# A change to a kernel

A Trainium2 kernel in Tile. Each change is traced through the code before it is run; then its result is given, and at the end why.

## The inputs

From the reference program:

~~~python
kernel_name = 'mk_gnn_preln_d1_gnn_r8_d8cb73'
_drawn_inputs = setup_inputs
def setup_inputs(seed: int=0):
    np.random.seed(seed)
    _w = jnp.asarray
    def _rec_inputs():
        import jax
        import jax.numpy as jnp
        _gk = jax.random.key(seed)
        x = -0.0001006 + 1 * jax.random.normal(jax.random.fold_in(_gk, 1), (12500, 48), jnp.float32)
        src = jax.random.randint(jax.random.fold_in(_gk, 2), (400000,), 0, 12500, jnp.int32)
        dst = jnp.minimum((12500 * jax.random.uniform(jax.random.fold_in(_gk, 3), (400000,)) ** 2.0).astype(jnp.int32), 99999)
        _o = jnp.argsort(dst, stable=True)
        src = src[_o]
        dst = dst[_o]
        edge_attr_32 = 0.000189758 + 1.00013 * jax.random.normal(jax.random.fold_in(_gk, 11), (400000, 32), jnp.float32)
        return (x, src, dst, edge_attr_32)
    x, src, dst, edge_attr_32 = _rec_inputs()
    def _L0_gnn_setup():
        import jax, jax.numpy as jnp
        import numpy as np
        N_NODES = 12500
        key = jax.random.key(seed)
        k1, k2, k3, k4, k5, k6 = jax.random.split(key, 6)
        node_dim, edge_dim, hidden = (48, 32, 128)
        E = 200000
        x = jax.random.normal(k1, (N_NODES, node_dim), dtype=jnp.float32)
        edge_index = jax.random.randint(k2, (2, E), 0, N_NODES, dtype=jnp.int64)
        edge_attr = jax.random.normal(k3, (E, edge_dim), dtype=jnp.float32)
        in_dim = 2 * node_dim + edge_dim
        s1 = 1.0 / np.sqrt(in_dim)
        s2 = 1.0 / np.sqrt(hidden)
        W1 = jax.random.uniform(k4, (in_dim, hidden), minval=-s1, maxval=s1, dtype=jnp.float32)
        b1 = jax.random.uniform(k5, (hidden,), minval=-s1, maxval=s1, dtype=jnp.float32)
        W2 = jax.random.uniform(k6, (hidden, node_dim), minval=-s2, maxval=s2, dtype=jnp.float32)
        b2 = jnp.zeros((node_dim,), dtype=jnp.float32)
        return {'x': x, 'edge_index': edge_index, 'edge_attr': edge_attr, 'W1': W1, 'b1': b1, 'W2': W2, 'b2': b2}
    _L0_gnn_all = _L0_gnn_setup()
    _L0_gnn_in = {k: v for k, v in _L0_gnn_all.items() if k in ('W1', 'b1', 'W2', 'b2')}
    del _L0_gnn_all
    return {'x': x, 'src': src, 'dst': dst, 'edge_attr_32': edge_attr_32, 'L0_gnn_W1': _L0_gnn_in['W1'], 'L0_gnn_b1': _L0_gnn_in['b1'], 'L0_gnn_W2': _L0_gnn_in['W2'], 'L0_gnn_b2': _L0_gnn_in['b2']}
def setup_inputs(seed=0):
    import zlib
    import numpy as np
    out = dict(_drawn_inputs(seed))
    spreads = {'L0_gnn_b2': (0.0, 0.1)}
    factors = {}
    for name, (base, spread) in spreads.items():
        noise = np.random.default_rng([zlib.crc32(name.encode()), seed]).standard_normal(out[name].shape)
        drawn = base * np.exp(spread * noise) if base else spread * noise
        out[name] = jnp.asarray(drawn.astype(out[name].dtype))
    for name, factor in factors.items():
        out[name] = (out[name] * factor).astype(out[name].dtype)
    return out
~~~

## The kernel

This version passes the check below. Parts that the changes do not touch are left out, as marked.

~~~python
from contextlib import ExitStack
import concourse.bass as bass
import concourse.tile as tile
from concourse import mybir
from concourse.masks import make_identity
from concourse._compat import with_exitstack
F32 = mybir.dt.float32
I32 = mybir.dt.int32
AF = mybir.ActivationFunctionType
ALU = mybir.AluOpType
AX = mybir.AxisListType
PSUM = bass.MemoryType.PSUM
DRAM = bass.MemoryType.DRAM
P = 128
N, D, DE, HID, E = 12500, 48, 32, 128, 400000
NR = 98
NPAD = P * NR
ROWS = 99 * P
NT = E // P
T = 8
CE = T * P
NCH = (NT + T - 1) // T
W = 80
GQ = 12
OFF = -(NCH - 3) % GQ
L = 1024
FAR = L - W
END_L = 4 * W
MID = FAR / 2
BLK = 512
STORE = 2
NOUT = NPAD + L
PIECES = 8
PIECE = NOUT // PIECES
FIRST = 8 * T
HALF = (W - 1) / 2
K = W + DE
I16 = mybir.dt.int16
U8 = mybir.dt.uint8
COLS = 1
ROWS0 = 1
END = NT // T
PARTS = (
    (True, 0, 24, 1), (True, 24, 18, 28), (True, 42, 12, 48),
    (False, 54, 28, 60), (False, 82, 32, 88),
)
PART = sum(n for _, _, n, _ in PARTS)
BASE = 120
RPART = 14
BT0 = 16512
SEG0 = 123424
SEG_SIZE = 8 * L
SEG, NEXT, SEG2 = 135, 136, 137
PLACE0 = 138
WIDTH = 140
SLOTS = (NCH + 2 + P - 1) // P
MOST = 32
def tiles_of(first, part):
    n = (END - first) * part // P
    return [first + (P * (j + 1) + part - 1) // part - 1 for j in range(n)]
BYCOLS = tiles_of(COLS, PART)
BYROWS = tiles_of(ROWS0, RPART)
EPS = 1e-5
G = 5
GTPI = 125
GNIT = NT // GTPI
GNACC = 4
def node_tables(nc, tc, keep, bt, x, ident, w1, b1, tab_a, tab_b, loads, most, check, rest):
    slices = [(0, 8), (8, 16), (24, 20), (44, 20), (64, 20), (84, 14)]
    ns = len(slices)
    x_v = x.rearrange("(p r) d -> p r d", p=P)
    tb_v = tab_b[:NPAD, :].rearrange("(p r) h -> p r h", p=P)
    ta_v = tab_a[:NPAD, :].rearrange("(p r) h -> p r h", p=P)
    with ExitStack() as es:
        node = es.enter_context(tc.tile_pool(name="node", bufs=3))
        ps_t = es.enter_context(tc.tile_pool(name="ps_t", bufs=3, space=PSUM))
        ps_n = es.enter_context(tc.tile_pool(name="ps_n", bufs=3, space=PSUM))
        ps_s = es.enter_context(tc.tile_pool(name="ps_s", bufs=1, space=PSUM))
        es.enter_context(tc.manual_schedule())
        eps = keep.tile([P, 1], F32, name="eps")
        nc.vector.memset(eps, EPS)
        wb = keep.tile([2 * D, 2, HID], F32, name="wb")
        wa = keep.tile([2 * D + 1, 2, HID], F32, name="wa")
        nc.vector.memset(wb, 0.0)
        nc.vector.memset(wa, 0.0)
        xs = []
        for j, (r0, rb) in enumerate(slices):
            t = keep.tile([P, rb, D], F32, name=f"xs{j}")
            nc.sync.dma_start(t, x_v[:, r0 : r0 + rb, :])
            xs.append(t)
        for k in range(2):
            nc.scalar.dma_start(wb[k * D : (k + 1) * D, k, :], w1[D : 2 * D, :])
        for k in range(2):
            nc.scalar.dma_start(wa[k * D : (k + 1) * D, k, :], w1[:D, :])
            nc.scalar.dma_start(wa[2 * D :, k, :], b1.rearrange("(o h) -> o h", o=1))
        first = keep.tile([P, 1], F32, name="first")
        nc.scalar.activation(first, eps, AF.Sqrt)
        hts = []
        for j, (r0, rb) in enumerate(slices):
            ht = keep.tile([2 * D + 1, rb // 2, P], F32, name=f"ht{j}")
            nc.gpsimd.memset(ht[2 * D :, :, :], 1.0)
            hts.append(ht)
        loads()
        each = ps_s.tile([P, 2, NR], F32, name="each")
        total, rstd = each[:, 0, :], each[:, 1, :]
        sqs = {}
        def centre(j):
            r0, rb = slices[j]
            h = xs[j]
            of = total[:, r0 : r0 + rb]
            nc.vector.tensor_reduce(of, h, AX.X, ALU.add)
            nc.vector.scalar_tensor_tensor(
                h, of.unsqueeze(2).to_broadcast([P, rb, D]), -1.0 / D, h,
                op0=ALU.mult, op1=ALU.add,
            )
            sqs[j] = node.tile([P, rb, D], F32, name="sq")
            nc.scalar.activation(sqs[j], h, AF.Square)
        def scale(j):
            r0, rb = slices[j]
            h = xs[j]
            of = rstd[:, r0 : r0 + rb]
            var = node.tile([P, rb], F32, name="var")
            nc.vector.tensor_reduce(var, sqs.pop(j), AX.X, ALU.add)
            std = node.tile([P, rb], F32, name="std")
            nc.scalar.activation(std, var, AF.Sqrt, bias=eps, scale=1.0 / D)
            nc.vector.reciprocal(of, std)
            nc.vector.tensor_mul(h, h, of.unsqueeze(2).to_broadcast([P, rb, D]))
        def turn(j):
            rb = slices[j][1]
            h = xs[j]
            for g in range(0, rb // 2, 4):
                n = min(4, rb // 2 - g)
                p_t = ps_t.tile([2 * D, 4, P], F32, name="p_t")
                for q in range(n):
                    nc.tensor.transpose(
                        p_t[:, q, :],
                        h[:, 2 * (g + q) : 2 * (g + q) + 2, :].rearrange("p r d -> p (r d)"),
                        ident,
                    )
                nc.scalar.activation(hts[j][: 2 * D, g : g + n, :], p_t[:, :n, :], AF.Relu)
        def table(j, wt, tv, dve):
            r0, rb = slices[j]
            rows = wt.shape[0]
            t = node.tile([P, rb, HID], F32, name="tab")
            for g in range(0, rb // 2, 2):
                n = min(2, rb // 2 - g)
                p_n = ps_n.tile([P, 2, 2 * HID], F32, name="p_n")
                for q in range(n):
                    nc.tensor.matmul(
                        p_n[:, q, :], hts[j][:rows, g + q, :],
                        wt.rearrange("k a h -> k (a h)"), start=True, stop=True,
                    )
                to = t[:, 2 * g : 2 * (g + n), :].rearrange("p r h -> p (r h)")
                of = p_n[:, :n, :].rearrange("p q h -> p (q h)")
                if dve and g % 4:
                    nc.vector.tensor_copy(to, of)
                else:
                    nc.scalar.copy(to, of)
            nc.sync.dma_start(tv[:, r0 : r0 + rb, :], t)
        def turned(j):
            r0, rb = slices[j]
            bt_v = bt.rearrange("h (p r) -> h p r", r=NR)
            for g in range(0, rb // 2, 4):
                n = min(4, rb // 2 - g)
                for k in range(2):
                    p_n = ps_n.tile([P, 2, 2 * HID], F32, name="p_n")
                    of = p_n.rearrange("h a b -> h (a b)")[:, : n * P]
                    nc.tensor.matmul(
                        of, wb[:, k, :],
                        hts[j][: 2 * D, g : g + n, :].rearrange("k q p -> k (q p)"),
                        start=True, stop=True,
                    )
                    r = r0 + 2 * g + k
                    to = bt_v[:, :, r : r + 2 * n - 1 : 2].rearrange("h p q -> h q p")
                    of = of.rearrange("h (q p) -> h q p", p=P)
                    if k:
                        nc.vector.tensor_copy(to, of)
                    else:
                        nc.scalar.copy(to, of)
        for i in range(ns + 3):
            if i < ns:
                centre(i)
            if 0 <= i - 1 < ns:
                scale(i - 1)
            if 0 <= i - 2 < ns:
                turn(i - 2)
            if i == ns + 1:
                most()
            if i == ns + 2:
                check()
            if 0 <= i - 3 < ns:
                table(i - 3, wb, tb_v, i >= ns)
        for j in range(ns):
            turned(j)
        for j in range(ns):
            table(j, wa, ta_v, True)
        rest()
def windows(nc, tc, gp, bt, ident, idx, x_t, tab_a, tab_b, dst, edge_t, w1, w2s, b2s, out_t):
    srci, rel, bw, wrow, last, degs = idx
    with ExitStack() as es:
        seg = es.enter_context(tc.tile_pool(name="segs", bufs=1))
        segs = [seg.tile([P, 2, L], F32, name=f"seg{k}") for k in range(2)]
        one = es.enter_context(tc.tile_pool(name="wone", bufs=1))
        ld = es.enter_context(tc.tile_pool(name="ld", bufs=3))
        gtp = es.enter_context(tc.tile_pool(name="gtp", bufs=3))
        wp = es.enter_context(tc.tile_pool(name="wp", bufs=3))
        ps_p = es.enter_context(tc.tile_pool(name="ps_p", bufs=2, space=PSUM))
        ps_g = es.enter_context(tc.tile_pool(name="ps_g", bufs=2, space=PSUM))
        ps_f = es.enter_context(tc.tile_pool(name="ps_f", bufs=1, space=PSUM))
        xp = es.enter_context(tc.tile_pool(name="xp", bufs=2))
        ps_w = es.enter_context(tc.tile_pool(name="ps_w", bufs=1, space=PSUM))
        wnum = ps_w.tile([P, W], F32, name="wnum")
        nc.vector.tensor_scalar_add(wnum, wrow, -HALF)
        bt8 = bt.bitcast(U8)
        for _, _, n, at in PARTS:
            nc.vector.tensor_scalar(
                last[:, :, at : at + n], last[:, :, at : at + n], 4, BT0,
                op0=ALU.mult, op1=ALU.add,
            )
        rows_at = slice(BASE, BASE + 1 + RPART)
# ... lines 221 to 238 left out
        for k in range(3):
            rhs = one.tile([P, HID], F32, name=f"rhs{k}")
# ... lines 241 to 245 left out
        def group(c):
            return divmod(c + OFF, GQ)
        def begin(g):
            return max(0, g * GQ - OFF)
        def numbers(c, at, n, engine):
            got = []
            for k in range(0, n, MOST):
                got += nc.values_load_multi_w_load_instructions(
                    last[c % P : c % P + 1, c // P, at + k : at + min(k + MOST, n)],
                    engines=[engine], min_val=0, max_val=1 << 23,
                    skip_runtime_bounds_check_because="numbers of nodes, and what is made of them",
                )[1]
            return got
        def node(n):
            return n.with_bounds(min_val=0, max_val=N - 1)
        def rows(c, nodes):
            for k, n in enumerate(nodes):
                e = (c - ROWS0) * RPART + k
                of = BYROWS[e // P]
                if of not in gss:
                    gss[of] = gtp.tile([P, HID], F32, name="gs")
                n = n.with_bounds(min_val=0, max_val=4 * HID * (N - 1))
                nc.sync.dma_start(
                    gss[of].bitcast(U8)[e % P : e % P + 1, :],
                    tab8[bass.ds(n, 4 * HID)].rearrange("(o h) -> o h", o=1),
                )
        regs = {}
        def load(c, part):
            dve, first, n, at = PARTS[part]
            n = max(0, min(n, len(BYCOLS) * P - ((c - COLS) * PART + first))) if c >= COLS else 0
            engine = mybir.EngineType.DVE if dve else mybir.EngineType.Activation
            if part == 0 and 2 <= c < NCH + 2:
                base, *nodes = numbers(c, at - 1, n + 1, engine)
                st[c - 2]["base"] = base
            else:
                nodes = numbers(c, at, n, engine) if n else []
            regs[c, part] = nodes
        def columns(c, part):
            dve, first, _, _ = PARTS[part]
            copy = nc.vector.tensor_copy if dve else nc.scalar.copy
            for k, at in enumerate(regs.pop((c, part), [])):
                j, e = divmod((c - COLS) * PART + first + k, P)
                of = BYCOLS[j]
                if of not in gts:
                    gts[of] = gtp.tile([HID, P], F32, name="gt")
                at = at.with_bounds(
                    min_val=BT0, max_val=BT0 + 4 * (N - 1), guaranteed_mod_val=0, out_of_modulus=4
                ) - BT0
                copy(gts[of][:, e : e + 1], bt8[:, bass.ds(at, 4)].bitcast(F32))
        def prepare(c):
            n = min(T, NT - c * T)
            at = c * CE
            m = max(0, min(RPART, len(BYROWS) * P - (c - ROWS0) * RPART)) if c >= ROWS0 else 0
            base, *nodes = numbers(c, BASE, 1 + m, mybir.EngineType.SP)
            rhs = rhss[c % 3]
            base = base.with_bounds(min_val=0, max_val=4 * HID * (N - 1))
            nc.sync.dma_start(
                rhs.bitcast(U8)[:W, :],
                taba8[bass.ds(base, 4 * HID * W)].rearrange("(w h) -> w h", w=W),
            )
            lhs = ld.tile([P, CE], F32, name="lhs")
            nc.sync.dma_start(lhs[W:K, : n * P], edge_t[:, at : at + n * P])
            row = ld.tile([W, CE], I16, name="row")
            nc.sync.dma_start(
                row[:, : n * P],
                dst[at : at + n * P].rearrange("(o e) -> o e", o=1).to_broadcast([W, n * P]),
            )
            st[c] = dict(n=n, rows=nodes)
            gb = gp.tile([P, T, HID], F32, name="gb")
            for t in range(n - (c in BYCOLS) - (c in BYROWS)):
                nc.gpsimd.indirect_dma_start(
                    out=gb[:, t, :], out_offset=None, in_=tab_b[:, :],
                    in_offset=bass.IndirectOffsetOnAxis(
                        ap=srci[:, c * T + t : c * T + t + 1], axis=0
                    ),
                )
            deg = degs[c % 3]
            nc.vector.tensor_scalar(
                lhs[:W, : n * P], row[:, : n * P], bw[:, c : c + 1], None,
                op0=ALU.is_equal, op1=ALU.add, accum_out=deg[:, :1],
            )
            load(c, 1)
            columns(c, 0)
            hot = wp.tile([P, T, W], F32, name="hot")
            nc.vector.tensor_tensor(
                hot[:, :n, :], wnum.unsqueeze(1).to_broadcast([P, n, W]),
                rel[:, c * T : c * T + n].unsqueeze(2).to_broadcast([P, n, W]), op=ALU.is_equal,
            )
            load(c, 2)
            st[c].update(rhs=rhs, lhs=lhs, gb=gb, deg=deg, hot=hot)
        def before(c):
            s = st[c]
            n = s["n"]
            pre = ps_p.tile([P, T, HID], F32, name="pre")
            for t in range(n):
                nc.tensor.matmul(
                    pre[:, t, :], s["lhs"][:K, t * P : (t + 1) * P], s["rhs"][:K, :],
                    start=True, stop=c not in BYCOLS or t < n - 1,
                )
            s["pre"], s["added"] = pre, n - (c in BYCOLS)
        def turned(c):
            if c in BYCOLS:
                s = st[c]
                nc.tensor.matmul(
                    s["pre"][:, s["n"] - 1, :], gts.pop(c), ident, start=False, stop=True
                )
        def hidden(c):
            s = st[c]
            n, m, pre = s["n"], s["added"], s["pre"]
            h = wp.tile([P, T, HID], F32, name="hid")
            g = m - (c in BYROWS)
            nc.vector.tensor_add(h[:, :g, :], pre[:, :g, :], s["gb"][:, :g, :])
            if g < m:
                nc.vector.tensor_add(h[:, g, :], pre[:, g, :], gss.pop(c))
            if m < n:
                nc.scalar.activation(h[:, m, :], pre[:, m, :], AF.Relu)
            nc.scalar.activation(h[:, :m, :], h[:, :m, :], AF.Relu)
            s["h"] = h
        def fold(c):
            s = st[c]
            n = s["n"]
            p_g = ps_g.tile([HID, 2, W], F32, name="p_g")
            for t in range(n):
                nc.tensor.matmul(
                    p_g[:, 0, :], s["h"][:, t, :], s["hot"][:, t, :], start=t == 0, stop=t == n - 1
                )
            nc.tensor.matmul(p_g[:, 1, :], s["deg"], ident[:W, :W], start=True, stop=True)
            s["p_g"] = p_g
        def add(c):
            s = st.pop(c)
            k = group(c)[0] % 2
            of = SEG0 + k * SEG_SIZE
            at = s["base"].with_bounds(
                min_val=of, max_val=of + 4 * FAR, guaranteed_mod_val=0, out_of_modulus=4
            ) - of
            to = segs[k].bitcast(U8)[:, :, bass.ds(at, 4 * W)].bitcast(F32)
            nc.vector.tensor_add(to, to, s["p_g"])
        xs = {}
        def segment_load(g):
            first, = numbers(begin(g), SEG, 1, mybir.EngineType.SP)
            xs[g] = xp.tile([D, L], F32, name="xseg")
            n = L if begin(g + 1) < NCH else END_L
            nc.sync.dma_start(xs[g][:, :n], x_t[:, bass.ds(node(first), n)])
        def segment_next(g):
            old, new = segs[g % 2], segs[(g + 1) % 2]
            if g > 0:
                for k in range(2):
                    nc.vector.memset(new[:, k, W:], 0.0)
            of, = numbers(begin(g), NEXT, 1, mybir.EngineType.DVE)
            nc.vector.tensor_copy(
                new[:, :, :W], old[:, :, bass.ds(of.with_bounds(min_val=0, max_val=FAR), W)]
            )
        def segment_sum(g, k, n):
            seg, s = segs[g % 2], slice(k * BLK, k * BLK + n)
            p_f = ps_f.tile([D, BLK], F32, name="p_f")
            nc.tensor.matmul(p_f[:, :n], w2s, seg[:, 0, s], start=True, stop=False)
            nc.tensor.matmul(p_f[:, :n], b2s[:1, :], seg[:1, 1, s], start=False, stop=True)
            nc.vector.tensor_add(xs[g][:, s], xs[g][:, s], p_f[:, :n])
        def segment_store(g, n):
            first, = numbers(begin(g), SEG, 1, mybir.EngineType.SP)
            nc.sync.dma_start(out_t[:, bass.ds(node(first), n)], xs.pop(g)[:, :n])
# ... lines 407 to 445 left out
def general(nc, tc, bt, ident, x_t, tab_a, tab_b, src_it, dst_it, dst, edge_t, w1, w2s, b2s,
            accs, out_t):
    with ExitStack() as es:
        one = es.enter_context(tc.tile_pool(name="gone", bufs=1))
        idxp = es.enter_context(tc.tile_pool(name="gidx", bufs=2))
        chp = es.enter_context(tc.tile_pool(name="gch", bufs=2))
        gp = es.enter_context(tc.tile_pool(name="gg", bufs=3))
        wp = es.enter_context(tc.tile_pool(name="gw", bufs=2))
        ps_p = es.enter_context(tc.tile_pool(name="g_p", bufs=2, space=PSUM))
        ps_g = es.enter_context(tc.tile_pool(name="g_g", bufs=1, space=PSUM))
        ps_m = es.enter_context(tc.tile_pool(name="g_m", bufs=1, space=PSUM))
        before = one.tile([P, P], F32, name="before")
# ... lines 458 to 464 left out
        spare = one.tile([P, 1], F32, name="spare")
        nc.gpsimd.iota(spare, pattern=[[0, 1]], base=NPAD, channel_multiplier=1,
                       allow_small_or_imprecise_dtypes=True)
        w1e = one.tile([DE, HID], F32, name="w1e")
        nc.scalar.dma_start(w1e, w1[2 * D :, :])
        zeros = one.tile([P, ROWS // P * D], F32, name="zeros")
# ... lines 471 to 473 left out
        with tc.For_i(0, GNIT, 1) as it:
            srci = idxp.tile([P, GTPI], I32, name="gsrci")
            nc.sync.dma_start(srci, src_it[bass.ds(it * P, P), :])
            dsti = idxp.tile([P, GTPI], I32, name="gdsti")
            nc.sync.dma_start(dsti, dst_it[bass.ds(it * P, P), :])
            to_spare = idxp.tile([P, GTPI], F32, name="to_spare")
            nc.vector.tensor_scalar(to_spare, dsti, -1.0, spare, op0=ALU.mult, op1=ALU.add)
            for g in range(GTPI // G):
                at = it * (GTPI * P) + g * G * P
                edges = chp.tile([DE, G * P], F32, name="gedges")
                nc.sync.dma_start(edges, edge_t[:, bass.ds(at, G * P)])
                rows = chp.tile([P, G, P], I32, name="grows")
# ... lines 486 to 490 left out
                ga = gp.tile([P, G, HID], F32, name="gga")
                gb = gp.tile([P, G, HID], F32, name="ggb")
# ... lines 493 to 500 left out
                same = wp.tile([P, G, P], F32, name="same")
# ... lines 502 to 505 left out
                again = wp.tile([P, G, P], F32, name="again")
                nc.vector.tensor_mul(again, same, before.unsqueeze(1).to_broadcast([P, G, P]))
                dup = wp.tile([P, G], F32, name="dup")
                nc.vector.tensor_reduce(dup, again, AX.X, ALU.max)
                nc.vector.tensor_mul(dup, dup, to_spare[:, cols])
                dest = wp.tile([P, G], I32, name="dest")
                nc.vector.tensor_tensor(dest, dup, dsti[:, cols], op=ALU.add)
                pre = ps_p.tile([P, G, HID], F32, name="gpre")
# ... lines 514 to 517 left out
                h = wp.tile([P, G, HID], F32, name="ghid")
# ... lines 519 to 521 left out
                p_g = ps_g.tile([HID, G, P], F32, name="gp_g")
                for t in range(G):
                    nc.tensor.matmul(p_g[:, t, :], h[:, t, :], same[:, t, :], start=True, stop=True)
                agg = wp.tile([HID, G, P], F32, name="gagg")
                nc.scalar.copy(agg, p_g)
                p_m = ps_m.tile([P, G, D], F32, name="gp_m")
# ... lines 528 to 530 left out
                msg = wp.tile([P, G, D], F32, name="gmsg")
# ... lines 532 to 539 left out
        with tc.tile_pool(name="gfin", bufs=1) as fin, tc.tile_pool(
            name="g_f", bufs=1, space=PSUM
        ) as ps_f:
            for r0 in range(0, NR, 14):
                s = slice(r0, r0 + 14)
                got = []
                for k in range(GNACC):
                    a = fin.tile([P, 14, D], F32, name=f"a{k}")
# ... lines 548 to 554 left out
                for r in range(14):
                    p_f = ps_f.tile([D, P], F32, name="p_f")
# ... lines 557 to 580 left out
):
    nc = tc.nc
    first = ctx.enter_context(tc.tile_pool(name="first", bufs=1))
    bt = first.tile([HID, NPAD], F32, name="bt")
    const = ctx.enter_context(tc.tile_pool(name="const", bufs=1))
    dram = ctx.enter_context(tc.tile_pool(name="dram", bufs=1, space=DRAM))
    tab_a = dram.tile([ROWS, HID], F32, name="tab_a")
    tab_b = dram.tile([NPAD, HID], F32, name="tab_b")
    accs = [dram.tile([ROWS, D], F32, name=f"acc{k}") for k in range(GNACC)]
    ident = const.tile([P, P], F32, name="ident")
    make_identity(nc, ident)
    w2s = const.tile([HID, D], F32, name="w2s")
    b2s = const.tile([P, D], F32, name="b2s")
    zrow = const.tile([P, HID], F32, name="zrow")
    nc.gpsimd.memset(zrow, 0.0)
    wrow = const.tile([P, W], F32, name="wrow")
    nc.gpsimd.iota(wrow, pattern=[[1, W]], base=0, channel_multiplier=0,
                   allow_small_or_imprecise_dtypes=True)
    wcol = const.tile([P, 1], F32, name="wcol")
    nc.gpsimd.iota(wcol, pattern=[[0, 1]], base=0, channel_multiplier=1,
                   allow_small_or_imprecise_dtypes=True)
    srci = const.tile([P, NT], I32, name="srci")
    rel = const.tile([P, NT], F32, name="rel")
    bw = const.tile([W, NCH], F32, name="bw")
    flag = const.tile([1, 1], I32, name="flag")
    last = const.tile([P, SLOTS, WIDTH], I32, name="last")
    degs = []
    for k in range(3):
        deg = const.tile([W, P], F32, name=f"deg{k}")
        nc.gpsimd.memset(deg, 0.0)
        degs.append(deg)
    gp = ctx.enter_context(tc.tile_pool(name="gp", bufs=6))
    with tc.tile_pool(name="keep", bufs=1) as keep, tc.tile_pool(
        name="ps_c", bufs=1, space=PSUM
    ) as ps_c:
        def loads():
            nc.sync.dma_start(dsts, dst_cols)
            nc.sync.dma_start(b0f, first_f.rearrange("(o c) -> o c", o=1).to_broadcast([P, NCH]))
            nc.sync.dma_start(far, places)
            nc.sync.dma_start(srci[:, :FIRST], src_cols[:, :FIRST])
            nc.sync.dma_start(last, src_last)
            nc.sync.dma_start(tab_a[NPAD:, :], zrow)
            nc.gpsimd.tensor_scalar_add(b0f, b0f, HALF)
            full = NT // T
            nc.gpsimd.tensor_tensor(
                rel[:, : full * T].rearrange("p (c t) -> p c t", t=T),
                dsts[:, : full * T].rearrange("p (c t) -> p c t", t=T),
                b0f[:, :full].unsqueeze(2).to_broadcast([P, full, T]), op=ALU.subtract,
            )
            if NT > full * T:
                nc.gpsimd.tensor_tensor(
                    rel[:, full * T :], dsts[:, full * T :],
                    b0f[:, full:].to_broadcast([P, NT - full * T]), op=ALU.subtract,
                )
            nc.gpsimd.tensor_tensor(dsts, rel, rel, op=ALU.mult)
            nc.gpsimd.tensor_tensor(off[:, :2, :], far[:, 1:3, :], far[:, :2, :], op=ALU.subtract)
            nc.gpsimd.tensor_tensor(off[:, 2, :], off[:, 0, :], off[:, 1, :], op=ALU.add)
            nc.gpsimd.tensor_tensor(off[:, 3, :], off[:, 0, :], far[:, 3, :], op=ALU.add)
            nc.gpsimd.tensor_scalar_add(off, off, -MID)
            nc.gpsimd.tensor_tensor(far, off, off, op=ALU.mult)
            spare = keep.tile([P, D], F32, name="spare")
            nc.gpsimd.indirect_dma_start(
                out=spare, out_offset=None, in_=x[:, :],
                in_offset=bass.IndirectOffsetOnAxis(ap=srci[:, :1], axis=0),
            )
        def rest():
            nc.sync.dma_start(w2s, w2)
            nc.sync.dma_start(b2s, b2.rearrange("(o d) -> o d", o=1).to_broadcast([P, D]))
            nc.sync.dma_start(srci[:, FIRST:], src_cols[:, FIRST:])
        furthest = keep.tile([P, 1], F32, name="furthest")
        widest = keep.tile([P, 1], F32, name="widest")
        far = keep.tile([P, 4, SLOTS], F32, name="far")
        off = keep.tile([P, 4, SLOTS], F32, name="off")
        def most():
            nc.vector.tensor_reduce(furthest, dsts, AX.X, ALU.max)
            nc.vector.tensor_reduce(
                widest, far.rearrange("p k c -> p (k c)"), AX.X, ALU.max
            )
            nc.vector.tensor_scalar(furthest, furthest, HALF * HALF, None, op0=ALU.is_gt)
            nc.vector.tensor_scalar(widest, widest, MID * MID, None, op0=ALU.is_gt)
            nc.vector.tensor_tensor(furthest, furthest, widest, op=ALU.max)
        def check():
            p_c = ps_c.tile([1, P], F32, name="p_c")
            nc.tensor.transpose(p_c, furthest, ident)
            out_of = keep.tile([1, 1], F32, name="out_of")
            nc.vector.tensor_reduce(out_of, p_c, AX.X, ALU.max)
            nc.vector.tensor_scalar(flag, out_of, 0.5, None, op0=ALU.is_gt)
            nc.vector.tensor_scalar_add(wcol, wcol, -HALF)
            nc.vector.tensor_scalar(bw, b0f[:W, :], wcol[:W, :], None, op0=ALU.add)
        dsts = keep.tile([P, NT], F32, name="dsts")
        b0f = keep.tile([P, NCH], F32, name="b0f")
        node_tables(nc, tc, keep, bt, x, ident, w1, b1, tab_a, tab_b, loads, most, check, rest)
    outside = nc.values_load(flag[:1, :1], min_val=0, max_val=1)
    with tc.If(outside == 0) as cmp:
        windows(nc, tc, gp, bt, ident, (srci, rel, bw, wrow, last, degs), x_t, tab_a, tab_b, dst16, edge_t,
                w1, w2s, b2s, out_t)
    with cmp.Else():
        general(nc, tc, bt, ident, x_t, tab_a, tab_b, src_it, dst_it, dst, edge_t, w1, w2s, b2s,
                accs, out_t)
def kernel(x, src, dst, edge_attr_32, L0_gnn_W1, L0_gnn_b1, L0_gnn_W2, L0_gnn_b2):
    import numpy as np
    import concourse.bacc as bacc
    from concourse.bass_utils import run_bass_kernel_spmd
    src, dst = np.asarray(src), np.asarray(dst)
    def by_lane(idx):
        a = idx.reshape(GNIT, GTPI, P).transpose(0, 2, 1)
        return np.ascontiguousarray(a).reshape(GNIT * P, GTPI)
    by_tile = src.reshape(NT, P)
    numbers = np.zeros((SLOTS * P, WIDTH), np.int32)
    first = dst[::CE]
    of = (np.arange(NCH) + OFF) // GQ
    seg = first[np.maximum(of * GQ - OFF, 0)]
    nxt = first[np.minimum(of * GQ - OFF + GQ, NCH - 1)]
    numbers[2 : NCH + 2, PARTS[0][3] - 1] = first
    numbers[2 : NCH + 2, SEG2] = seg
    numbers[2 : NCH + 2, PLACE0] = SEG0 + of % 2 * SEG_SIZE
    numbers[:NCH, BASE] = first
    numbers[:NCH, SEG] = seg
# ... lines 699 to 701 left out
    for _, k, n, at in PARTS:
        numbers[COLS : COLS + len(cols), at : at + n] = cols[:, k : k + n]
    in_rows = np.array(BYROWS) * T + T - 1 - np.isin(BYROWS, BYCOLS)
    rows = by_tile[in_rows].reshape(-1)
    rows = np.pad(rows, (0, -len(rows) % RPART)).reshape(-1, RPART)
    numbers[ROWS0 : ROWS0 + len(rows), BASE + 1 : BASE + 1 + RPART] = rows
    last = np.ascontiguousarray(numbers.reshape(SLOTS, P, WIDTH).transpose(1, 0, 2))
# ... lines 709 to 732 left out
    args = [
        nc.dram_tensor(f"in_{k}", a.shape, mybir.dt.from_np(a.dtype), kind="ExternalInput").ap()
        for k, a in arrays.items()
    ]
    args.append(nc.dram_tensor("out_x", (D, NOUT), F32, kind="ExternalOutput").ap())
# ... lines 738 to 742 left out
~~~

## The check

Each version is built for the chip and then run in the instruction-level simulator with its race detector on. The run must end, and the outputs must be finite and agree with the reference within bounds. A version can fail by a data race, a semaphore race, a deadlock, NaN or inf, wrong values, a read of memory that it has not written, or a refusal by the build. The simulator fills memory that was never written with NaN and refuses most reads of bytes that still belong to an earlier tile. Tile gives a tile its slot at its first write; tiles of one tag take their slots in the order in which the code first writes them, while other ready work may be reordered; a deadlock over slots is found when the kernel is built.

## Change 1, to the kernel above

~~~diff
--- before.py
+++ after.py
@@ -32,12 +32,15 @@
 NOUT = NPAD + L
 PIECES = 8
 PIECE = NOUT // PIECES
-FIRST = 8 * T
+XC = 5
+XD = 64
+XSLICES = ((0, 16), (16, 16), (32, 8))
+FIRST = 16 * T
 HALF = (W - 1) / 2
 K = W + DE
 I16 = mybir.dt.int16
 U8 = mybir.dt.uint8
-COLS = 1
+COLS = XC
 ROWS0 = 1
 END = NT // T
 PARTS = (
@@ -65,59 +68,76 @@
 GTPI = 125
 GNIT = NT // GTPI
 GNACC = 4
-def node_tables(nc, tc, keep, bt, x, ident, w1, b1, tab_a, tab_b, loads, most, check, rest):
+def node_tables(nc, tc, keep, bt, x, srci, src_cols, ident, w1, b1, wb, tab_a, tab_b, xh, loads,
+                most, check, rest):
     slices = [(0, 8), (8, 16), (24, 20), (44, 20), (64, 20), (84, 14)]
     ns = len(slices)
+    nx = len(XSLICES)
     x_v = x.rearrange("(p r) d -> p r d", p=P)
     tb_v = tab_b[:NPAD, :].rearrange("(p r) h -> p r h", p=P)
     ta_v = tab_a[:NPAD, :].rearrange("(p r) h -> p r h", p=P)
     with ExitStack() as es:
         node = es.enter_context(tc.tile_pool(name="node", bufs=3))
-        ps_t = es.enter_context(tc.tile_pool(name="ps_t", bufs=3, space=PSUM))
-        ps_n = es.enter_context(tc.tile_pool(name="ps_n", bufs=3, space=PSUM))
+        tabs = es.enter_context(tc.tile_pool(name="tabs", bufs=2))
+        ps_t = es.enter_context(tc.tile_pool(name="ps_t", bufs=2, space=PSUM))
+        ps_n = es.enter_context(tc.tile_pool(name="ps_n", bufs=2, space=PSUM))
         ps_s = es.enter_context(tc.tile_pool(name="ps_s", bufs=1, space=PSUM))
         es.enter_context(tc.manual_schedule())
+        nc.sync.dma_start(srci[:, :FIRST], src_cols[:, :FIRST])
         eps = keep.tile([P, 1], F32, name="eps")
         nc.vector.memset(eps, EPS)
-        wb = keep.tile([2 * D, 2, HID], F32, name="wb")
-        wa = keep.tile([2 * D + 1, 2, HID], F32, name="wa")
-        nc.vector.memset(wb, 0.0)
-        nc.vector.memset(wa, 0.0)
-        xs = []
+        wa = keep.tile([P, HID], F32, name="wa")
+        xs, sizes, at = [], [], []
         for j, (r0, rb) in enumerate(slices):
-            t = keep.tile([P, rb, D], F32, name=f"xs{j}")
-            nc.sync.dma_start(t, x_v[:, r0 : r0 + rb, :])
+            t = keep.tile([P, rb, XD], F32, name=f"xs{j}")
+            nc.sync.dma_start(t[:, :, :D], x_v[:, r0 : r0 + rb, :])
             xs.append(t)
-        for k in range(2):
-            nc.scalar.dma_start(wb[k * D : (k + 1) * D, k, :], w1[D : 2 * D, :])
-        for k in range(2):
-            nc.scalar.dma_start(wa[k * D : (k + 1) * D, k, :], w1[:D, :])
-            nc.scalar.dma_start(wa[2 * D :, k, :], b1.rearrange("(o h) -> o h", o=1))
+            sizes.append(rb)
+            at.append(r0)
+        for j, (t0, n) in enumerate(XSLICES):
+            t = keep.tile([P, n, XD], F32, name=f"xg{j}")
+            for k in range(n):
+                nc.gpsimd.indirect_dma_start(
+                    out=t[:, k, :D], out_offset=None, in_=x[:, :],
+                    in_offset=bass.IndirectOffsetOnAxis(
+                        ap=srci[:, t0 + k : t0 + k + 1], axis=0
+                    ),
+                )
+            xs.append(t)
+            sizes.append(n)
+            at.append(NR + t0)
+        for t in xs:
+            nc.vector.memset(t[:, :, D:], 1.0)
+        for k in range(0, P, XD):
+            nc.scalar.dma_start(wb[k : k + D, :], w1[D : 2 * D, :])
+        for k in range(0, P, XD):
+            nc.scalar.dma_start(wa[k : k + D, :], w1[:D, :])
+            nc.scalar.dma_start(wa[k + D : k + D + 1, :], b1.rearrange("(o h) -> o h", o=1))
         first = keep.tile([P, 1], F32, name="first")
         nc.scalar.activation(first, eps, AF.Sqrt)
-        hts = []
-        for j, (r0, rb) in enumerate(slices):
-            ht = keep.tile([2 * D + 1, rb // 2, P], F32, name=f"ht{j}")
-            nc.gpsimd.memset(ht[2 * D :, :, :], 1.0)
-            hts.append(ht)
+        hts = [
+            keep.tile([P, rb // 2, P], F32, name=f"ht{j}") for j, (_, rb) in enumerate(slices)
+        ] + list(xh)
         loads()
-        each = ps_s.tile([P, 2, NR], F32, name="each")
+        each = ps_s.tile([P, 2, NR + XC * T], F32, name="each")
         total, rstd = each[:, 0, :], each[:, 1, :]
         sqs = {}
         def centre(j):
-            r0, rb = slices[j]
-            h = xs[j]
+            r0, rb = at[j], sizes[j]
+            h = xs[j][:, :, :D]
             of = total[:, r0 : r0 + rb]
             nc.vector.tensor_reduce(of, h, AX.X, ALU.add)
             nc.vector.scalar_tensor_tensor(
                 h, of.unsqueeze(2).to_broadcast([P, rb, D]), -1.0 / D, h,
                 op0=ALU.mult, op1=ALU.add,
             )
-            sqs[j] = node.tile([P, rb, D], F32, name="sq")
+            sqs[j] = hts[j].rearrange("p q e -> p (q e)")[:, : rb * D].rearrange(
+                "p (r d) -> p r d", d=D
+            )
             nc.scalar.activation(sqs[j], h, AF.Square)
         def scale(j):
-            r0, rb = slices[j]
-            h = xs[j]
+            r0, rb = at[j], sizes[j]
+            h = xs[j][:, :, :D]
             of = rstd[:, r0 : r0 + rb]
             var = node.tile([P, rb], F32, name="var")
             nc.vector.tensor_reduce(var, sqs.pop(j), AX.X, ALU.add)
@@ -126,76 +146,86 @@
             nc.vector.reciprocal(of, std)
             nc.vector.tensor_mul(h, h, of.unsqueeze(2).to_broadcast([P, rb, D]))
         def turn(j):
-            rb = slices[j][1]
+            rb = sizes[j]
             h = xs[j]
             for g in range(0, rb // 2, 4):
                 n = min(4, rb // 2 - g)
-                p_t = ps_t.tile([2 * D, 4, P], F32, name="p_t")
+                p_t = ps_t.tile([P, 4, P], F32, name="p_t")
                 for q in range(n):
                     nc.tensor.transpose(
                         p_t[:, q, :],
                         h[:, 2 * (g + q) : 2 * (g + q) + 2, :].rearrange("p r d -> p (r d)"),
                         ident,
                     )
-                nc.scalar.activation(hts[j][: 2 * D, g : g + n, :], p_t[:, :n, :], AF.Relu)
-        def table(j, wt, tv, dve):
+                nc.scalar.activation(hts[j][:, g : g + n, :], p_t[:, :n, :], AF.Relu)
+        def table(j, wt, rows, tv, dve):
             r0, rb = slices[j]
-            rows = wt.shape[0]
-            t = node.tile([P, rb, HID], F32, name="tab")
-            for g in range(0, rb // 2, 2):
-                n = min(2, rb // 2 - g)
-                p_n = ps_n.tile([P, 2, 2 * HID], F32, name="p_n")
+            t = tabs.tile([P, rb, HID], F32, name="tab")
+            t_v = t.rearrange("p (q k) h -> p k q h", k=2)
+            for g in range(0, rb // 2, 4):
+                n = min(4, rb // 2 - g)
+                p_n = ps_n.tile([P, 2, 4, HID], F32, name="p_n")
                 for q in range(n):
-                    nc.tensor.matmul(
-                        p_n[:, q, :], hts[j][:rows, g + q, :],
-                        wt.rearrange("k a h -> k (a h)"), start=True, stop=True,
-                    )
-                to = t[:, 2 * g : 2 * (g + n), :].rearrange("p r h -> p (r h)")
-                of = p_n[:, :n, :].rearrange("p q h -> p (q h)")
-                if dve and g % 4:
-                    nc.vector.tensor_copy(to, of)
-                else:
-                    nc.scalar.copy(to, of)
+                    for k in range(2):
+                        part = slice(k * XD, k * XD + rows)
+                        nc.tensor.matmul(
+                            p_n[:, k, q, :], hts[j][part, g + q, :], wt[part, :],
+                            start=True, stop=True,
+                        )
+                for k in range(2):
+                    if dve and k:
+                        nc.vector.tensor_copy(t_v[:, k, g : g + n, :], p_n[:, k, :n, :])
+                    else:
+                        nc.scalar.copy(t_v[:, k, g : g + n, :], p_n[:, k, :n, :])
             nc.sync.dma_start(tv[:, r0 : r0 + rb, :], t)
         def turned(j):
             r0, rb = slices[j]
             bt_v = bt.rearrange("h (p r) -> h p r", r=NR)
             for g in range(0, rb // 2, 4):
                 n = min(4, rb // 2 - g)
+                p_n = ps_n.tile([P, 2, 4, P], F32, name="p_n")
                 for k in range(2):
-                    p_n = ps_n.tile([P, 2, 2 * HID], F32, name="p_n")
-                    of = p_n.rearrange("h a b -> h (a b)")[:, : n * P]
+                    part = slice(k * XD, k * XD + D)
                     nc.tensor.matmul(
-                        of, wb[:, k, :],
-                        hts[j][: 2 * D, g : g + n, :].rearrange("k q p -> k (q p)"),
+                        p_n[:, k, :n, :].rearrange("h q p -> h (q p)"), wb[part, :],
+                        hts[j][part, g : g + n, :].rearrange("k q p -> k (q p)"),
                         start=True, stop=True,
                     )
+                for k in range(2):
                     r = r0 + 2 * g + k
                     to = bt_v[:, :, r : r + 2 * n - 1 : 2].rearrange("h p q -> h q p")
-                    of = of.rearrange("h (q p) -> h q p", p=P)
                     if k:
-                        nc.vector.tensor_copy(to, of)
+                        nc.vector.tensor_copy(to, p_n[:, k, :n, :])
                     else:
-                        nc.scalar.copy(to, of)
+                        nc.scalar.copy(to, p_n[:, k, :n, :])
         for i in range(ns + 3):
-            if i < ns:
+            if i <= ns:
                 centre(i)
-            if 0 <= i - 1 < ns:
+            if 0 <= i - 1 <= ns:
                 scale(i - 1)
-            if 0 <= i - 2 < ns:
+            if 0 <= i - 2 <= ns:
                 turn(i - 2)
             if i == ns + 1:
                 most()
             if i == ns + 2:
                 check()
             if 0 <= i - 3 < ns:
-                table(i - 3, wb, tb_v, i >= ns)
+                table(i - 3, wb, D, tb_v, i >= ns)
+        for j in range(ns):
+            table(j, wa, D + 1, ta_v, True)
+            if j == ns - 2:
+                centre(ns + 1)
+        scale(ns + 1)
+        turn(ns + 1)
         for j in range(ns):
             turned(j)
-        for j in range(ns):
-            table(j, wa, ta_v, True)
+            if j == ns - 2:
+                centre(ns + 2)
+        scale(ns + 2)
+        turn(ns + 2)
         rest()
-def windows(nc, tc, gp, bt, ident, idx, x_t, tab_a, tab_b, dst, edge_t, w1, w2s, b2s, out_t):
+def windows(nc, tc, gp, bt, ident, idx, xh, wb, x_t, tab_a, tab_b, dst, edge_t, w1, w2s, b2s,
+            out_t):
     srci, rel, bw, wrow, last, degs = idx
     with ExitStack() as es:
         seg = es.enter_context(tc.tile_pool(name="segs", bufs=1))
@@ -311,8 +341,8 @@
                 dst[at : at + n * P].rearrange("(o e) -> o e", o=1).to_broadcast([W, n * P]),
             )
             st[c] = dict(n=n, rows=nodes)
-            gb = gp.tile([P, T, HID], F32, name="gb")
-            for t in range(n - (c in BYCOLS) - (c in BYROWS)):
+            gb = gp.tile([P, T, HID], F32, name="gb") if c >= XC else None
+            for t in range(n - (c in BYCOLS) - (c in BYROWS) if c >= XC else 0):
                 nc.gpsimd.indirect_dma_start(
                     out=gb[:, t, :], out_offset=None, in_=tab_b[:, :],
                     in_offset=bass.IndirectOffsetOnAxis(
@@ -340,8 +370,16 @@
             for t in range(n):
                 nc.tensor.matmul(
                     pre[:, t, :], s["lhs"][:K, t * P : (t + 1) * P], s["rhs"][:K, :],
-                    start=True, stop=c not in BYCOLS or t < n - 1,
-                )
+                    start=True, stop=c >= XC and (c not in BYCOLS or t < n - 1),
+                )
+                if c < XC:
+                    tile_of = c * T + t
+                    j = max(k for k, (t0, _) in enumerate(XSLICES) if t0 <= tile_of)
+                    q, k = divmod(tile_of - XSLICES[j][0], 2)
+                    part = slice(k * XD, k * XD + D)
+                    nc.tensor.matmul(
+                        pre[:, t, :], xh[j][part, q, :], wb[part, :], start=False, stop=True
+                    )
             s["pre"], s["added"] = pre, n - (c in BYCOLS)
         def turned(c):
             if c in BYCOLS:
@@ -353,6 +391,10 @@
             s = st[c]
             n, m, pre = s["n"], s["added"], s["pre"]
             h = wp.tile([P, T, HID], F32, name="hid")
+            s["h"] = h
+            if c < XC:
+                nc.scalar.activation(h[:, :n, :], pre[:, :n, :], AF.Relu)
+                return
             g = m - (c in BYROWS)
             nc.vector.tensor_add(h[:, :g, :], pre[:, :g, :], s["gb"][:, :g, :])
             if g < m:
@@ -360,7 +402,6 @@
             if m < n:
                 nc.scalar.activation(h[:, m, :], pre[:, m, :], AF.Relu)
             nc.scalar.activation(h[:, :m, :], h[:, :m, :], AF.Relu)
-            s["h"] = h
         def fold(c):
             s = st[c]
             n = s["n"]
@@ -609,40 +650,18 @@
         deg = const.tile([W, P], F32, name=f"deg{k}")
         nc.gpsimd.memset(deg, 0.0)
         degs.append(deg)
+    wb = const.tile([P, HID], F32, name="wb")
+    xh = [const.tile([P, n // 2, P], F32, name=f"xh{j}") for j, (_, n) in enumerate(XSLICES)]
     gp = ctx.enter_context(tc.tile_pool(name="gp", bufs=6))
     with tc.tile_pool(name="keep", bufs=1) as keep, tc.tile_pool(
         name="ps_c", bufs=1, space=PSUM
     ) as ps_c:
         def loads():
-            nc.sync.dma_start(dsts, dst_cols)
             nc.sync.dma_start(b0f, first_f.rearrange("(o c) -> o c", o=1).to_broadcast([P, NCH]))
+            nc.sync.dma_start(rel, dst_cols)
             nc.sync.dma_start(far, places)
-            nc.sync.dma_start(srci[:, :FIRST], src_cols[:, :FIRST])
             nc.sync.dma_start(last, src_last)
             nc.sync.dma_start(tab_a[NPAD:, :], zrow)
-            nc.gpsimd.tensor_scalar_add(b0f, b0f, HALF)
-            full = NT // T
-            nc.gpsimd.tensor_tensor(
-                rel[:, : full * T].rearrange("p (c t) -> p c t", t=T),
-                dsts[:, : full * T].rearrange("p (c t) -> p c t", t=T),
-                b0f[:, :full].unsqueeze(2).to_broadcast([P, full, T]), op=ALU.subtract,
-            )
-            if NT > full * T:
-                nc.gpsimd.tensor_tensor(
-                    rel[:, full * T :], dsts[:, full * T :],
-                    b0f[:, full:].to_broadcast([P, NT - full * T]), op=ALU.subtract,
-                )
-            nc.gpsimd.tensor_tensor(dsts, rel, rel, op=ALU.mult)
-            nc.gpsimd.tensor_tensor(off[:, :2, :], far[:, 1:3, :], far[:, :2, :], op=ALU.subtract)
-            nc.gpsimd.tensor_tensor(off[:, 2, :], off[:, 0, :], off[:, 1, :], op=ALU.add)
-            nc.gpsimd.tensor_tensor(off[:, 3, :], off[:, 0, :], far[:, 3, :], op=ALU.add)
-            nc.gpsimd.tensor_scalar_add(off, off, -MID)
-            nc.gpsimd.tensor_tensor(far, off, off, op=ALU.mult)
-            spare = keep.tile([P, D], F32, name="spare")
-            nc.gpsimd.indirect_dma_start(
-                out=spare, out_offset=None, in_=x[:, :],
-                in_offset=bass.IndirectOffsetOnAxis(ap=srci[:, :1], axis=0),
-            )
         def rest():
             nc.sync.dma_start(w2s, w2)
             nc.sync.dma_start(b2s, b2.rearrange("(o d) -> o d", o=1).to_broadcast([P, D]))
@@ -652,7 +671,27 @@
         far = keep.tile([P, 4, SLOTS], F32, name="far")
         off = keep.tile([P, 4, SLOTS], F32, name="off")
         def most():
-            nc.vector.tensor_reduce(furthest, dsts, AX.X, ALU.max)
+            nc.vector.tensor_scalar_add(b0f, b0f, HALF)
+            full = NT // T
+            nc.vector.tensor_tensor(
+                rel[:, : full * T].rearrange("p (c t) -> p c t", t=T),
+                rel[:, : full * T].rearrange("p (c t) -> p c t", t=T),
+                b0f[:, :full].unsqueeze(2).to_broadcast([P, full, T]), op=ALU.subtract,
+            )
+            if NT > full * T:
+                nc.vector.tensor_tensor(
+                    rel[:, full * T :], rel[:, full * T :],
+                    b0f[:, full:].to_broadcast([P, NT - full * T]), op=ALU.subtract,
+                )
+            nc.vector.tensor_reduce(ends[:, 0:1], rel, AX.X, ALU.max)
+            nc.vector.tensor_reduce(ends[:, 1:2], rel, AX.X, ALU.min)
+            nc.vector.tensor_tensor(ends, ends, ends, op=ALU.mult)
+            nc.vector.tensor_reduce(furthest, ends, AX.X, ALU.max)
+            nc.vector.tensor_tensor(off[:, :2, :], far[:, 1:3, :], far[:, :2, :], op=ALU.subtract)
+            nc.vector.tensor_tensor(off[:, 2, :], off[:, 0, :], off[:, 1, :], op=ALU.add)
+            nc.vector.tensor_tensor(off[:, 3, :], off[:, 0, :], far[:, 3, :], op=ALU.add)
+            nc.vector.tensor_scalar_add(off, off, -MID)
+            nc.vector.tensor_tensor(far, off, off, op=ALU.mult)
             nc.vector.tensor_reduce(
                 widest, far.rearrange("p k c -> p (k c)"), AX.X, ALU.max
             )
@@ -667,13 +706,14 @@
             nc.vector.tensor_scalar(flag, out_of, 0.5, None, op0=ALU.is_gt)
             nc.vector.tensor_scalar_add(wcol, wcol, -HALF)
             nc.vector.tensor_scalar(bw, b0f[:W, :], wcol[:W, :], None, op0=ALU.add)
-        dsts = keep.tile([P, NT], F32, name="dsts")
+        ends = keep.tile([P, 2], F32, name="ends")
         b0f = keep.tile([P, NCH], F32, name="b0f")
-        node_tables(nc, tc, keep, bt, x, ident, w1, b1, tab_a, tab_b, loads, most, check, rest)
+        node_tables(nc, tc, keep, bt, x, srci, src_cols, ident, w1, b1, wb, tab_a, tab_b, xh, loads,
+                    most, check, rest)
     outside = nc.values_load(flag[:1, :1], min_val=0, max_val=1)
     with tc.If(outside == 0) as cmp:
-        windows(nc, tc, gp, bt, ident, (srci, rel, bw, wrow, last, degs), x_t, tab_a, tab_b, dst16, edge_t,
-                w1, w2s, b2s, out_t)
+        windows(nc, tc, gp, bt, ident, (srci, rel, bw, wrow, last, degs), xh, wb, x_t, tab_a, tab_b, dst16,
+                edge_t, w1, w2s, b2s, out_t)
     with cmp.Else():
         general(nc, tc, bt, ident, x_t, tab_a, tab_b, src_it, dst_it, dst, edge_t, w1, w2s, b2s,
                 accs, out_t)
~~~

### Trace

1. The diff, hunk by hunk.
- Constants: `XC = 5`, `XD = 64`, `XSLICES` covering 40 edge tiles, `FIRST = 128`, `COLS = 5`.
- `node_tables` head: new pool `tabs` (bufs 2), `ps_t` and `ps_n` go to bufs 2. `xs` tiles become [128, rb, 64], three gathered `xg` tiles are added, `wa` and `wb` become [128, 128] with no memset. `hts` become [128, rb/2, 128] plus `xh`, and `each` is [128, 2, 138].
- `centre`/`scale`: `sq` now lives inside `hts[j]`.
- `turn`: `p_t` is [128, 4, 128].
- `table`/`turned`: `p_n` is [128, 2, 4, 128], with matmuls on partition ranges 0.. and 64...
- Driver loop: gathered slices 6, 7, 8 are interleaved.
- `prepare`: no `gb` for c < 5.
- `before`: a second matmul into `pre[:, t, :]` from `xh`, `wb`.
- `hidden`: Relu straight from `pre` for c < 5.
- Top level: `wb`, `xh` in `const`; `dsts` removed, `rel` loaded directly; the gpsimd arithmetic moves into `most()` on VectorE; new tile `ends`.

2. PSUM space in `node_tables`. `p_t` is 512 fp32, one bank, times 2 gives 2. `p_n` is 1024 fp32, two banks, times 2 gives 4. `each` is 276 × 4 = 1104 bytes, one bank. `p_c` takes one. The total is 8 of 8 banks, which fits exactly.

3. SBUF in the node phase, bytes per partition. `bt` 50176. `const`: `srci` and `rel` 12500 each, `bw` 1564, `last` 4 × 140 × 4 = 2240, `degs` 1536, `xh` 20 × 512 = 10240, the small tiles about 2800, together about 43400. `gp` 6 × 4096 = 24576. `keep`: `xs` 98 × 256 = 25088, `xg` 10240, `ht` 49 × 512 = 25088, `b0f` 1564, the rest about 800, together about 62800. `tabs` 2 × 10240 = 20480. The sum is about 202000 against about 208 KiB, more than 5 KiB clear. The `windows` total cannot be formed, since lines 221 to 238 and 241 to 245 are left out.

4. Unwritten bytes of `wa` and `wb`, now that both memsets are gone. `wb[k : k + D, :]` is written for k = 0, 64, so rows 0–47 and 64–111. Its reads are `wt[part, :]` with `rows = D` and `wb[part, :]` with `slice(k * XD, k * XD + D)`, the same rows. `wa` has rows 0–48 and 64–112 written, and `rows = D + 1` reads exactly those. No unwritten row is touched.

5. Pad columns and the ones row. `nc.vector.memset(t[:, :, D:], 1.0)` covers columns 48–63 of all nine tiles, and the normalisation works on `xs[j][:, :, :D]` only. The transpose input of two rows is 128 contiguous columns, so partitions 48 and 112 of `p_t` hold 1.0 and Relu keeps them. They meet the `b1` rows 48 and 112 of `wa`.

6. Squares inside `hts[j]`. For rb = 20 they need 960 columns of 1280; for rb = 8, 384 of 512. `scale(j)` reads them before `turn(j)` overwrites all 128 partitions of the same tile, and Tile tracks both under one name. Offsets `at = 98, 114, 130` with sizes 16, 16, 8 end at 138, the width of `each`. Slice 6 gets `centre` at i = 6, `scale` at 7, `turn` at 8; slices 7 and 8 follow later. `srci[:, :FIRST]` is loaded first and covers columns 0–39.

7. Row tiles in `table` and `turned`. k = 0 uses array rows from 0, k = 1 rows from 64, so these are different row tiles. Do they share a bank? `p_n[:, k, q, :]` starts at k × 512 + q × 128 elements, so k = 0 writes the first bank and k = 1 the second. In `turned` each k writes up to 512 columns of its own bank. The `k` axis of `p_n` keeps the row tiles apart. The copies split the same way, ScalarE on the first bank and VectorE on the second. `t_v` maps row 2q + k, matching the pair transposed in `turn`.

8. `most()`. `rel` minus `b0f` runs in place with identical ranges. The larger of max² and min² equals the largest square, so `furthest` is unchanged. `b0f` gains `HALF` at i = 7, before `check()` reads it at i = 8. The removed gpsimd block carried only waits on `dsts`, `far` and `spare`; Tile regenerates those for `rel` and `far`.

9. Chunks below 5 and the column and row lists. `tiles_of(5, 114)` starts at 5 + (128 + 113)//114 − 1 = 6, so no c < 5 is in `BYCOLS`. `tiles_of(1, 14)` starts at 1 + 141//14 − 1 = 10. The early `return` in `hidden` therefore leaves no `gts` or `gss` entry unpopped. The host table uses `numbers[COLS : ...]`, consistent with `(c - COLS)`.

10. The written-bits in `before`. `pre` is [128, 8, 128], so t = 0–3 share one bank and t = 4–7 the next. The order is start on t, accumulate on t, start on t + 1. The Trainium skill, "PSUM — Partial Sum Buffer", states that a first matmul clears the bits of its whole bank but not the data. Group t is complete before t + 1 clears them, so in program order the sums survive.

11. Row tiles in `before`. For c = 0: t = 0 gives j = 0, q = 0, k = 0, `part` 0–47; t = 1 gives k = 1, `part` 64–111; t = 7 gives q = 3, k = 1. For c = 4, t = 7: tile 39, j = 2, q = 3, k = 1. The first matmul contracts `lhs[:K]`, K = 112 rows from partition 0. The added one contracts 48 rows, from partition 0 or from partition 64. So the TensorE stream into the first bank reads: 112 rows from 0, 48 rows from 0, 112 rows from 0, 48 rows from 64, 112 rows from 0. The matmul at `part` 64–111 sits at a different row position from its neighbours and writes the same bank and all four quadrants, and even the same columns as the matmul just before it.

12. What orders them? The Trainium skill, "TensorE: Matmul & The Clock Gate", states that matmuls start and end in program order, yet tiles in different row groups overlap in time. The PSUM page adds that different row tiles may not write one bank together and that software must synchronise them. Tile gives two TensorE instructions queue order only, and no line between the two matmuls adds a wait; unlike `p_n`, `pre` has no per-k bank. Against this: the 112-row matmul spans the rows that the 48-row one uses, and the Trainium skill does not say whether that overlap, or a change of tile size, serialises them. The question stays open, leaning to a conflict.

13. Weighing. Steps 2 to 10 close. The one access that no printed line orders is `nc.tensor.matmul(pre[:, t, :], xh[j][part, q, :], wb[part, :], start=False, stop=True)` at odd t, first met at c = 0, t = 1, provided the `windows` branch is taken. The added 10.7 KB in `const` could overflow SBUF in `windows` or `general`, which would be met earlier, at build, but that sum cannot be formed. The forecast is a PSUM bank conflict between row tiles in `pre`, with a pass as the close alternative if the overlapping rows serialise the pair.

Verdict before the run: it fails with a data race (chance of passing: 42 in 100).

### Result

The version failed with a data race.

~~~text
PsumBankConflict: PSUM bank conflict (core 0): PE WRITE(pre_1028) and the earlier PE WRITE(pre_1028) both use PSUM bank 0, partitions 0-31, and nothing orders them: the earlier instruction is PE instruction #296 and engine PE is only synchronized with PE instructions through #294. PSUM collision: two Tensor Engine matmuls from different row tiles (stationary operands at SBUF partitions 0 and 64, tiling mode 64x128) write the same PSUM bank quadrant (partitions 0-127 and 0-127) without ordering. The PE array runs different row tiles of one tiling mode concurrently; on trn2 this is NRT error 1004 (PSUM_COLLISION) at 4 or more fp32 columns per matmul and silently wrong sums at 1-2 columns.
Prior Instruction I-1030 :  PE Matmult out=[dt.float32@pre_1028_set:[[1024, 128], [1, 128]]] in=[dt.float32@wb_94_set:[[128, 48], [1, 128]], dt.float32@xh0_95_set:[[1024, 48], [1, 128]]] start_tensor_calc=False stop_tensor_calc=True tile_size=(64, 128) tile_position=(0, 0) 
Current Instruction I-1032 :  PE Matmult out=[dt.float32@pre_1028_set+128:[[1024, 128], [1, 128]]] in=[dt.float32@wb_94_set+8192:[[128, 48], [1, 128]], dt.float32@xh0_95_set+65536:[[1024, 48], [1, 128]]] start_tensor_calc=False stop_tensor_calc=True tile_size=(64, 128) tile_position=(64, 0) 
~~~

## Trying a fix

Steps 11 and 12 found this fault. `pre_1028` is chunk 0; I-1030 and I-1032 are the `xh` matmuls of t = 0 and t = 1, at rows 0 and 64 of mode 64x128, both in bank 0. A repair must keep even and odd t in different banks.

~~~diff
--- before.py
+++ after.py
@@ -364,4 +364,6 @@
             load(c, 2)
             st[c].update(rhs=rhs, lhs=lhs, gb=gb, deg=deg, hot=hot)
+        def slot(c, t):
+            return t if c >= XC else t % 2 * (T // 2) + t // 2
         def before(c):
             s = st[c]
@@ -370,5 +372,5 @@
             for t in range(n):
                 nc.tensor.matmul(
-                    pre[:, t, :], s["lhs"][:K, t * P : (t + 1) * P], s["rhs"][:K, :],
+                    pre[:, slot(c, t), :], s["lhs"][:K, t * P : (t + 1) * P], s["rhs"][:K, :],
                     start=True, stop=c >= XC and (c not in BYCOLS or t < n - 1),
                 )
@@ -379,5 +381,6 @@
                     part = slice(k * XD, k * XD + D)
                     nc.tensor.matmul(
-                        pre[:, t, :], xh[j][part, q, :], wb[part, :], start=False, stop=True
+                        pre[:, slot(c, t), :], xh[j][part, q, :], wb[part, :],
+                        start=False, stop=True,
                     )
             s["pre"], s["added"] = pre, n - (c in BYCOLS)
@@ -409,5 +412,6 @@
             for t in range(n):
                 nc.tensor.matmul(
-                    p_g[:, 0, :], s["h"][:, t, :], s["hot"][:, t, :], start=t == 0, stop=t == n - 1
+                    p_g[:, 0, :], s["h"][:, slot(c, t), :], s["hot"][:, t, :],
+                    start=t == 0, stop=t == n - 1,
                 )
             nc.tensor.matmul(p_g[:, 1, :], s["deg"], ident[:W, :W], start=True, stop=True)
~~~

For c < 5, even t fill slots 0 to 3 in one bank and odd t slots 4 to 7 in the next, so each bank meets one row tile of mode 64x128. `hidden` keeps slot order and `fold` undoes it against `hot`. Each group still ends before the next start in its bank, and no memory is added. The remaining risks are the 112-row neighbours, if a change of tiling mode also conflicts, and a fault later in the run that this one hid. Chance of passing: 82 in 100.

The patched version passed the check.

The pass confirms that tying the parity of t to a bank cures the fault, and that the checker accepts the 112-row neighbours; the patched version was not run on a chip. No wait, tile or byte is added and no part of the change is given up. "A repair must keep even and odd t in different banks" is too strong: a semaphore wait between the row tiles would also order them.

## Why change 1 failed

The deciding rule is in the Trainium skill, "PSUM — Partial Sum Buffer": different row tiles of one tiling mode may not write one bank quadrant unsynchronised. Before the change every matmul into `pre` started at partition 0, so queue order was enough.

On trn2 such a collision is error 1004 at 4 or more fp32 columns per matmul, but no chip run shown here tells whether the intervening 112-row matmul keeps this pair apart there.

The trace in hindsight. Steps 11 and 12 found the line, bank, trip and rule, but weighed the wrong partner: the pair is the two 48-row matmuls of t = 0 and t = 1, in different columns, not the 112-row neighbour. The results settle step 12's doubt for the checker alone: the patched version still has a 112-row matmul beside each 48-row one, and it passed.

False steps. Step 3, "the small tiles about 2800": they sum to 2248 bytes. The step also leaves out `var` and `std` of the pool `node`, at most 480 bytes before padding, which does not change that the sum fits. Step 7, "VectorE on the second": in `table` with `dve` false (i = 3–5) ScalarE copies both banks. Step 8, "only waits on `dsts`, `far` and `spare`": the block also read the loaded `b0f` and `srci`.

Step 13's space doubt rested on left-out lines; the build accepted the kernel, and the patched version keeps `wb` and `xh`.

To carry over. When a change adds matmuls whose operands start at different row tiles, here partition 0 or 64 by loop index, list for each PSUM bank and quadrant every row tile that writes it, and compare all matmuls of one tile size, not just neighbours in the queue. Tie the row tile to the bank index, or put a wait between them.
